# A change to a kernel

A Trainium2 kernel in raw Bass. Each change is traced through the code before it is run; then its result is given, and at the end why.

## The kernel

This version passes the check below. Parts that the changes do not touch are left out, as marked.

~~~python
import math
from contextlib import ExitStack, contextmanager
import concourse.bass as bass
from concourse import mybir
ALU = mybir.AluOpType
ACT = mybir.ActivationFunctionType
F32 = mybir.dt.float32
F32R = mybir.dt.float32r
I32 = mybir.dt.int32
U32 = mybir.dt.uint32
BF16 = mybir.dt.bfloat16
AX_X = mybir.AxisListType.X
P = 128
D = 512
KD = D // P
NODES = 1250
NT = 125
T = NODES // NT
HEADS, DH = 8, 64
LN_EPS = 1e-5
FLOW_EPS = 1e-6
EDGES = 40000
# ... lines 23 to 29 stand in the diff
SLOTS_PER_P = NG * CHUNKS
ONE_HOT = T * BUCKET
FULL = EDGES // P
REST = EDGES - FULL * P
DST = NB * BUCKET
SECTION = 40
SECTIONS = EP // SECTION
BANKS = 4
SIDE = (3, 6)
SIDE_IN_ATTEND = {0: ((6, "turn"),), 1: ((6, 0),), 3: ((6, 1), (7, "turn")), 5: ((7, 0),), 7: ((7, 1), (8, "turn"))}
SIDE_BEHIND_ATTEND = ((8, 0), (8, 1), (9, "turn"))
SIDE_IN_FF = {2: ((9, 0),), 4: ((9, 1),)}
BANK = SECTION // BANKS
EXPERTS_0 = 16
EXPERTS = 8
DFF = 2048
GCN = 128
SLOT_TILES = (2 * NODES + EXPERTS * (P - 1)) // P
class Steps:
    def __init__(self, engine, semaphore):
        self.engine, self.semaphore = engine, semaphore
        self.before, self.done, self.round, self.per_round = 0, 0, None, 0
    def count(self):
        if self.round is None:
            return self.before + self.done
        return self.round * self.per_round + (self.before + self.done)
    def step(self, instruction):
        instruction.then_inc(self.semaphore, 1)
        self.done += 1
    def settle(self):
        self.engine.wait_ge(self.semaphore, self.count())
    def link(self, instruction):
        self.step(instruction)
        self.settle()
    @contextmanager
    def rounds(self, n, per_round):
        self.before, self.done = self.before + self.done, 0
# ... lines 67 to 70 left out
        self.before, self.done, self.round = self.before + n * per_round, 0, None
# ... lines 72 to 91 left out
def in_turn(first, third, n, ways):
    for t in range(n + 2):
        if t < n:
            first(t, t % ways)
        if t >= 2:
            third(t - 2, (t - 2) % ways)
def nothing(t, u):
    pass
def is_tile(t, n):
    return isinstance(t, int) and t == n
def tile(a, t):
    return a[0:NT, t, :] if isinstance(t, int) else a[0:NT, bass.ds(t, 1), :].squeeze(1)
def column(a, t):
    return a[0:NT, t:t + 1] if isinstance(t, int) else a[0:NT, bass.ds(t, 1)]
# ... lines 106 to 110 left out
def over_head(a):
    return a.unsqueeze(2).broadcast_to([NT, HEADS, DH])
class Memory:
# ... lines 114 to 121 left out
    def sem(self, name):
        semaphore = self.stack.enter_context(self.nc.semaphore(self.prefix + name))
        self.numbers.append(semaphore.num)
        return semaphore
# ... lines 126 to 131 left out
class Norm:
    def __init__(self, m, name):
# ... lines 134 to 136 left out
        self.var_ready = m.sem(name + "_var_ready")
        self.std_ready = m.sem(name + "_std_ready")
    def tile_stats(self, t):
        return self.stats[0:NT, t, :] if isinstance(t, int) else self.stats[0:NT, bass.ds(t, 1), :].squeeze(1)
# ... lines 141 to 158 left out
        v.scalar_tensor_tensor(var, diff, 0.25, var, ALU.mult, ALU.add).then_inc(self.var_ready, 1)
        steps.engine.wait_ge(self.std_ready, 1 if t is None else t + 1)
        steps.link(v.reciprocal(rstd, std))
        steps.link(v.tensor_tensor(std, rstd, rstd, ALU.mult))
        steps.link(v.tensor_tensor(std, std, var, ALU.mult))
        steps.link(v.tensor_scalar(std, std, -0.5, 1.5, ALU.mult, ALU.add))
        steps.link(v.tensor_tensor(rstd, rstd, std, ALU.mult))
    def root(self, nc, act, t=None):
        act.wait_ge(self.var_ready, 1 if t is None else t + 1)
        std, var = (a[0:NT, :] if t is None else column(a, t) for a in (self.std, self.var))
        nc.scalar.activation(std, var, ACT.Sqrt).then_inc(self.std_ready, 1)
    def apply(self, nc, out, x, t):
        return nc.vector.tensor_scalar(out, x, column(self.mean, t), column(self.rstd, t),
                                       ALU.subtract, ALU.mult)
class Positions:
    def __init__(self, nc, m, qkv, work, work2, turned, mixed_w, k_sum, q_sum, kv_t, banks):
        flat = qkv[:].rearrange("p a t d -> p (a t d)")
        half = NB * EP // 2
        self.hot = flat[:, 0:half].bitcast(BF16).rearrange("p (b e) -> p b e", b=NB)
        self.base_row = flat[0:2, half:2 * half].bitcast(BF16).rearrange("p (b e) -> p b e", b=NB)
        self.chosen = flat[:, 2 * half:2 * half + NB * SECTION].rearrange("p (j b e) -> p j b e", j=BANKS, b=NB)
        pieces = []
        for buffer in (work[:].rearrange("p u d -> p (u d)"), work2[:].rearrange("p u d -> p (u d)"),
                       turned[:].rearrange("p u k n -> p (u k n)")):
            pieces += [buffer[:, i * EP:(i + 1) * EP] for i in range(3)]
        self.src_i, self.dst_i, self.bucket_i, self.low_i = (p.bitcast(I32) for p in pieces[:4])
        self.weight, self.low, self.block, self.src_f, self.rank = pieces[4:9]
        self.fill = mixed_w[:].rearrange("p k d -> p (k d)")[:, 0:SLOTS_PER_P * 4].rearrange("p (s f) -> p s f", f=4)
        self.high_r = m.sb("high_r", [P, EP], F32R)
        self.bucket = m.sb("bucket", [P, EP], BF16)
        self.before, self.ones = m.sb("before_h", [P, P], BF16), m.sb("ones_h", [P, P], BF16)
        self.zeros = m.sb("zeros", [P, D])
        self.records, self.edge_slot = m.sb("records", [P, EP, 4]), m.sb("edge_slot", [P, EP], U32)
        self.ones_e, self.ends, self.base = self.rank[0:NB], k_sum[0:NB, 0:EP], q_sum[0:NB, 0:EP]
        self.base_i = kv_t[0:NB].rearrange("p k n -> p (k n)")[:, 0:EP].bitcast(I32)
# ... lines 194 to 200 stand in the diff
        self.ps_first, self.ps_table = banks[0:NB, 1, 0:1], banks[0:1, 2, 0:NG]
        names = ("padded dst_loaded loaded made filled zeroed hot_made totalled grouped offset past_made tabled base_made base_stored "
                 "base_loaded placed taken slots_made chain")
        self.s = {n: m.sem("po_" + n) for n in names.split()}
    def section(self, a, n, j):
        at = n * SECTION + j * BANK
        return a[:, :, at:at + BANK]
    def load(self, sp, A, g):
        s = self.s
        for to, name, arrived in ((self.dst_i, "dst", s["dst_loaded"]), (self.src_i, "src", s["loaded"]),
                                  (self.weight, "edge_weight", s["loaded"])):
            sp.dma_start(to[:, 0:FULL], A[name][0:FULL * P].rearrange("(p e) -> p e", e=FULL)).then_inc(arrived, 16)
            if name == "dst":
                sp.wait_ge(s["padded"], 3)
            sp.dma_start(to[0:REST, FULL:FULL + 1], A[name][FULL * P:EDGES].rearrange("(p e) -> p e", e=1)).then_inc(arrived, 16)
        for cut in ROW_CUTS:
            sp.dma_start(g.x[cut], A["x"].rearrange("(t p) d -> p t d", p=NT)[cut]).then_inc(g.x_loaded, 16)
        sp.wait_ge(s["made"], 1)
        sp.dma_start(g.sorted_edges.rearrange("(p s) f -> p s f", p=P), self.fill).then_inc(s["filled"], 16)
    def constants(self, nc, pool, g):
        s = self.s
        nc.gpsimd.memset(self.fill, -1.0).then_inc(s["made"], 1)
        nc.gpsimd.memset(self.ones[:], 1.0).then_inc(s["made"], 1)
        nc.gpsimd.memset(g.ones[:], 1.0).then_inc(s["made"], 1)
        pool.wait_ge(s["made"], 3)
        nc.gpsimd.affine_select(out=self.before[:], in_=self.ones[:], compare_op=ALU.is_gt, fill=0.0, base=0,
                                pattern=[[1, P]], channel_multiplier=-1).then_inc(s["made"], 1)
        nc.gpsimd.affine_select(out=g.before[:], in_=g.ones[:], compare_op=ALU.is_gt, fill=0.0, base=0,
                                pattern=[[1, P]], channel_multiplier=-1).then_inc(s["made"], 1)
        nc.gpsimd.iota(g.iota[:], pattern=[[1, ONE_HOT]], base=0, channel_multiplier=0,
                       allow_small_or_imprecise_dtypes=True).then_inc(s["made"], 1)
        nc.gpsimd.memset(g.ident[:], 0.0).then_inc(s["made"], 1)
        pool.wait_ge(s["made"], 7)
        nc.gpsimd.affine_select(out=g.ident[:], in_=g.ident[:], compare_op=ALU.not_equal, fill=1.0, base=0,
# ... lines 235 to 237 left out
    def scatter(self, nc, pool, g):
        s = self.s
        pool.wait_ge(s["filled"], 16)
        for n in range(SECTIONS):
            pool.wait_ge(s["slots_made"], n + 1)
            for e in range(n * SECTION, min((n + 1) * SECTION, FULL + 1)):
                rows = P if e < FULL else REST
                nc.gpsimd.indirect_dma_start(
                    g.sorted_edges, bass.IndirectOffsetOnAxis(ap=self.edge_slot[0:rows, e:e + 1], axis=0),
                    self.records[0:rows, e, :], None).then_inc(g.scattered, 16)
        pool.wait_ge(g.scattered, 16 * (FULL + 1))
    def mark(self, nc, dve, c):
        s, v, r = self.s, nc.vector, slice(0, P)
        v.memset(self.dst_i[:, FULL:EP], DST).then_inc(s["padded"], 1)
        v.memset(self.src_i[:, FULL:EP], 0).then_inc(s["padded"], 1)
        v.memset(self.weight[:, FULL:EP], 0.0).then_inc(s["padded"], 1)
        dve.wait_ge(s["dst_loaded"], 32)
        c.link(v.tensor_scalar(self.bucket_i[r], self.dst_i[r], 5, None, ALU.logical_shift_right))
        c.link(v.tensor_copy(self.bucket[r], self.bucket_i[r]))
        for b in range(NB):
            last = v.tensor_scalar(self.hot[r, b, :], self.bucket[r], float(b), None, ALU.is_equal)
        last.then_inc(s["hot_made"], 1)
    def record(self, nc, dve, c, g):
        s, v, r = self.s, nc.vector, slice(0, P)
        records, block, src_f = self.records, self.block, self.src_f
        c.step(v.memset(block, 0.0))
        c.step(v.memset(self.ones_e, 1.0))
        c.step(v.tensor_scalar(self.low_i[r], self.dst_i[r], BUCKET - 1, None, ALU.bitwise_and))
        dve.wait_ge(s["loaded"], 64)
        c.step(v.tensor_copy(self.high_r[r], self.weight[r]))
        c.link(v.tensor_copy(src_f[r], self.src_i[r]))
        c.step(v.tensor_copy(self.low[r], self.low_i[r]))
        c.step(v.tensor_copy(records[r, :, 2], self.high_r[r]))
        c.step(v.tensor_tensor(records[r, :, 3], self.weight[r], self.high_r[r], ALU.subtract))
        for n in range(1, T):
            c.link(v.scalar_tensor_tensor(block[r], src_f[r], float(NT * n), block[r], ALU.is_ge, ALU.add))
        c.step(v.scalar_tensor_tensor(records[r, :, 0], block[r], -float(NT), src_f[r], ALU.mult, ALU.add))
        c.link(v.scalar_tensor_tensor(records[r, :, 1], block[r], float(BUCKET), self.low[r], ALU.mult, ALU.add))
    def bases(self, nc, dve, c, g):
        s, v = self.s, nc.vector
        dve.wait_ge(s["totalled"], 1)
# ... lines 279 to 285 stand in the diff
        c.link(v.tensor_scalar(self.first[:], self.ps_first, float(GROUP), None, ALU.mult))
        c.link(v.scalar_tensor_tensor(self.base, self.ends, self.first[:, 0:1], self.ps_total, ALU.add, ALU.subtract))
        c.link(v.tensor_copy(self.base_i, self.base))
        c.link(v.tensor_scalar(self.base_i, self.base_i, 255, None, ALU.bitwise_and))
        c.link(v.tensor_copy(self.base_h[:, 1, :], self.base_i))
        v.tensor_tensor(self.base_h[:, 0, :], self.base, self.base_h[:, 1, :], ALU.subtract).then_inc(s["base_made"], 1)
        v.tensor_scalar(self.past, g.iota[0:NB, 0:NG], self.last[:, 0:1], None, ALU.is_ge).then_inc(s["past_made"], 1)
        dve.wait_ge(s["tabled"], 1)
        c.link(v.tensor_scalar(self.table, self.ps_table, float(NB - 1), float(BUCKET), ALU.min, ALU.mult))
        v.tensor_copy(g.group_offset[0:1, :], self.table).then_inc(s["taken"], 2)
    def move_bases(self, act, cell):
        s = self.s
        act.wait_ge(s["base_made"], 1)
        act.dma_start(cell.rearrange("h (b e) -> b h e", b=NB), self.base_h[:]).then_inc(s["base_stored"], 16)
        act.wait_ge(s["base_stored"], 16)
        act.dma_start(self.base_row.rearrange("h b e -> h (b e)"), cell).then_inc(s["base_loaded"], 16)
    def ranks(self, nc, dve, c, g):
        s, v, r = self.s, nc.vector, slice(0, P)
        for n in range(SECTIONS):
            at = slice(n * SECTION, (n + 1) * SECTION)
            dve.wait_ge(s["placed"], n + 1)
            hot = self.hot[r, :, at].rearrange("p b (j e) -> p j b e", j=BANKS)
            ps = self.ps[r, n % 2, :, 0:NB * BANK].rearrange("p j (b e) -> p j b e", b=NB)
            c.step(v.tensor_tensor(self.chosen[r], ps, hot, ALU.mult))
            c.settle()
            rank = self.rank[r, at]
            v.reduce_sum(rank.rearrange("p (j e) -> p j e", j=BANKS), self.chosen[r].rearrange("p j b e -> p j e b"),
                         AX_X).then_inc(s["taken"], 1)
            dve.wait_ge(s["taken"], n + 3)
            rank_i, low = self.slot_i[r, 0, :], self.slot_i[r, 1, :]
            c.link(v.tensor_copy(rank_i, rank))
            c.step(v.tensor_scalar(low, rank_i, P - 1, None, ALU.bitwise_and))
            c.link(v.tensor_scalar(rank_i, rank_i, 7, None, ALU.logical_shift_right))
            v.scalar_tensor_tensor(self.edge_slot[r, at], low, float(SLOTS_PER_P), rank_i,
                                   ALU.mult, ALU.add).then_inc(s["slots_made"], 1)
            dve.wait_ge(s["slots_made"], n + 1)
    def count(self, pe, g):
# ... lines 323 to 325 left out
        for e in range(EP):
# ... lines 327 to 329 left out
        pe.matmul(self.ps_first, g.before[0:NB, 0:NB], self.groups[:], start=True, stop=True).then_inc(s["offset"], 1)
        pe.wait_ge(s["past_made"], 1)
        pe.matmul(self.ps_table, g.ones[0:NB, 0:1], self.past, start=True, stop=True).then_inc(s["tabled"], 1)
        pe.wait_ge(s["base_loaded"], 16)
        for n in range(SECTIONS):
            pe.wait_ge(s["taken"], n + 1 if n > 1 else 2)
            for j in range(BANKS):
                out = self.ps[0:P, n % 2, j, 0:NB * BANK].rearrange("p (b e) -> p b e", b=NB)
# ... lines 338 to 340 left out
class Shared:
    def __init__(self, nc, stack):
# ... lines 343 to 345 left out
        self.before, self.iota = m.sb("before", [P, P]), m.sb("iota", [P, ONE_HOT])
# ... lines 347 to 349 left out
        self.group_offset = m.sb("group_offset", [1, NG], I32)
        self.x_loaded = m.sem("x_loaded")
        self.scattered, self.rows_scattered = m.sem("scattered"), m.sem("rows_scattered")
        self.low_gathered, self.gathered = ([m.sem(f"{n}{t}") for t in range(T)] for n in ("low_gathered", "gathered"))
        self.slot_tiles = SLOT_TILES + 2
        self.edge_base = nc.dram_tensor("edge_base", (2, NB * EP), BF16).ap()
        self.neighbour = nc.dram_tensor("neighbour", (NODES, D), F32).ap()
        self.own = nc.dram_tensor("own", (NODES, D), F32).ap()
        self.sorted_edges = nc.dram_tensor("sorted_edges", (NG * GROUP, 4), F32).ap()
        self.slot_rows = nc.dram_tensor("slot_rows", (self.slot_tiles * P, D), F32).ap()
        self.slot_out = nc.dram_tensor("slot_out", ((SLOT_TILES + 1) * P, D), F32).ap()
def load_matrix(sp, buffer, matrix, arrived):
    sp.dma_start(buffer[:], matrix.rearrange("(k p) n -> p k n", p=P)).then_inc(arrived, 16)
def load_row(sp, buffer, vector, arrived):
    sp.dma_start(buffer[:], vector.partition_broadcast(P)).then_inc(arrived, 16)
class Cut:
    def __init__(self, arena):
        self.arena, self.used = arena, 0
    def take(self, *shape):
        size = math.prod(shape)
        part = self.arena[:, self.used:self.used + size]
        self.used += size
        if len(shape) == 1:
            return part
        if len(shape) == 2:
            return part.rearrange("p (a b) -> p a b", a=shape[0])
        return part.rearrange("p (a b c) -> p a b c", a=shape[0], b=shape[1])
def flow_attention(nc, A, g, arena):
    with ExitStack() as stack:
# ... lines 379 to 385 left out
        kv_t, k_sum, q_sum, b2 = cut.take(KD, P), cut.take(D), cut.take(D), cut.take(D)
        assert cut.used <= 2 * T * DST
# ... lines 388 to 391 left out
        after = Cut(arena[:, 2 * T * DST + T * D:])
# ... lines 393 to 405 left out
        positions = Positions(nc, m, qkv, work, work2, turned, mixed_w, k_sum, q_sum, kv_t, banks[:])
        names = ("weights in_ready turned_out turned_ready q_done k_done v_done q_out k_out v_out q_ready k_ready "
# ... lines 408 to 410 left out
                 "cleared act_cleared d_in d_turned d_ready d_done d_out f_in f_turned f_ready h_done h_ready f_done f_out chain")
        s = {n: m.sem(n) for n in names.split()}
# ... lines 413 to 419 left out
        def _(sp):
# ... lines 421 to 438 left out
            sp.dma_start(g.slot_rows.rearrange("(n p) d -> p n d", p=P),
                         positions.zeros[:].unsqueeze(1).broadcast_to([P, g.slot_tiles, D])).then_inc(positions.s["zeroed"], 16)
            sp.dma_start(g.slot_out.rearrange("(n p) d -> p n d", p=P),
                         positions.zeros[:].unsqueeze(1).broadcast_to([P, SLOT_TILES + 1, D])).then_inc(positions.s["zeroed"], 16)
            for t in range(T):
                for i, to in enumerate((g.neighbour, g.own)):
                    sp.wait_ge(s["side_copied"], 2 * t + i + 1)
                    for cut in ROW_CUTS:
                        sp.dma_start(to[tile_rows(cut, t)], side_out[cut, 2 * (t % 2) + i, :]).then_inc(s[f"side_stored{t % 2}"], 16)
# ... lines 448 to 463 left out
        def _(dve):
            v = nc.vector
            c = Steps(dve, s["chain"])
# ... lines 467 to 487 left out
            def add_bias(name, ps, to, t):
                dve.wait_ge(s[name + "_done"], t + (3 if name == "v" else 1))
                v.tensor_tensor(tile(to, t), out(ps), rows["b" + name][r, :], ALU.add).then_inc(s[name + "_out"], 1)
            def add_to_sums(t):
                for name, of, total in (("q", q, q_sum), ("k", k, k_sum)):
# ... lines 493 to 510 left out
            def softened(ps, to):
                c.step(v.tensor_scalar(to[:], ps, FLOW_EPS, None, ALU.add))
            def dots(sink_to, source_to):
                with c.rounds(T // 2, 8) as j:
                    for u in range(2):
                        t = j * 2 + u
                        for buf, a, b_, to in ((work, q, k_sum, sink_to), (work2, k, q_sum, source_to)):
                            c.step(v.scalar_tensor_tensor(buf[r, u, :], tile(a, t), FLOW_EPS, b_[r, :], ALU.add, ALU.mult))
                    c.settle()
                    for u in range(2):
                        t = j * 2 + u
                        for buf, to in ((work, sink_to), (work2, source_to)):
                            c.step(v.reduce_sum(tile(to, t), heads(buf[r, u, :]), AX_X))
# ... lines 524 to 527 left out
            softened(ps_k, k_sum)
            softened(ps_q, q_sum)
# ... lines 530 to 543 left out
            softened(ps_k, k_sum)
            softened(ps_q, q_sum)
# ... lines 546 to 561 left out
            c.step(v.tensor_tensor(sink[r], sink[r], e_sum[r, :].unsqueeze(1).broadcast_to([NT, T, HEADS]), ALU.mult))
# ... lines 563 to 608 left out
        def _(act):
# ... lines 610 to 612 left out
            def copy_turned(done, ready, used, t, u):
                act.wait_ge(done, t + 3)
                act.wait_ge(used, t + 1)
# ... lines 616 to 618 left out
            def sigmoids(t, u):
                for name, to in (("q", q), ("k", k)):
                    act.wait_ge(s[name + "_out"], t + 2)
                    nc.scalar.activation(tile(to, t), tile(to, t), ACT.Sigmoid).then_inc(s[name + "_ready"], 1)
# ... lines 623 to 642 left out
            def clear(part):
                n = part.shape[1] // D
                nc.scalar.copy(part.rearrange("p (n d) -> p n d", n=n),
                               positions.zeros[:].unsqueeze(1).broadcast_to([P, n, D])).then_inc(s["act_cleared"], 1)
            def late_side(t, part):
                if part == "turn":
# ... lines 649 to 652 left out
                if part == 0:
                    act.wait_ge(s[f"side_stored{t % 2}"], 64 * (t // 2))
                act.wait_ge(s["side_done"], 2 * t + part + 1)
                nc.scalar.copy(side_out[0:NT, 2 * (t % 2) + part, :], late_outputs[part][0:NT, :]).then_inc(s["side_copied"], 1)
# ... lines 657 to 660 left out
            behind_mix += [kv_t.rearrange("p k n -> p (k n)"), k_sum, q_sum]
# ... lines 662 to 664 left out
            for t in range(T):
                if t + 1 < T:
                    copy_d(t + 1)
                for part in SIDE_IN_ATTEND.get(t, ()):
                    late_side(*part)
# ... lines 670 to 672 left out
            for part in SIDE_BEHIND_ATTEND:
                late_side(*part)
# ... lines 675 to 682 left out
            for t in range(T):
# ... lines 684 to 686 left out
                for part in SIDE_IN_FF.get(t, ()):
                    late_side(*part)
# ... lines 689 to 697 left out
        def _(pe):
# ... lines 699 to 734 left out
            pe.matmul(ps_q, ones, q_sum[0:NT, :], start=True, stop=True)
            pe.wait_ge(s["k_summed"], T - 1)
            pe.matmul(ps_k, ones, k_sum[0:NT, :], start=True, stop=True).then_inc(s["sums_done"], 1)
# ... lines 738 to 795 left out
            def late_side(t, part):
                if part == "turn":
# ... lines 798 to 803 left out
                pe.wait_ge(s["side_copied"], 2 * t - 1 + part)
                weight, ps = w[("Wq", "Wk")[part]], late_outputs[part]
                for i in range(KD):
                    last = pe.matmul(ps[0:NT, :], late_turned[:, t % 2, i * NT:(i + 1) * NT], weight[:, i, :], start=(i == 0),
                                     stop=(part == 0 and i == KD - 1))
                if part == 1:
# ... lines 810 to 812 left out
            turn_d(0, 0)
            for t in range(T):
                if t + 1 < T:
                    turn_d(t + 1, (t + 1) % 2)
                attend(t, t % 2)
                for part in SIDE_IN_ATTEND.get(t, ()):
                    late_side(*part)
            for part in SIDE_BEHIND_ATTEND:
                late_side(*part)
            pe.wait_ge(s["d_out"], T + 1)
            def ff_up(t, u):
                pe.wait_ge(s["f_ready"], t + 1)
                pe.wait_ge(s["h_ready"], t * 2 + 2)
                for half, ps in enumerate((ps_a, ps_b)):
                    for i in range(KD):
                        last = pe.matmul(ps[:, 0:NT], w1[:, i, half * P:(half + 1) * P], turned[:, u, i, :],
                                         start=(i == 0), stop=(i == KD - 1))
                last.then_inc(s["h_done"], 1)
            def ff_down(t, u):
                pe.wait_ge(s["h_ready"], t * 2 + 4)
                pe.wait_ge(s["f_out"], t + 1)
                for i in range(2):
                    last = pe.matmul(ps_c[0:NT, :], hidden[:, u, i, :], w2[:, i, :], start=(i == 0), stop=(i == 1))
                last.then_inc(s["f_done"], 1)
            turn_f = turn(s["f_in"], s["f_turned"], work)
            turn_f(0, 0)
            for t in range(T):
                ff_up(t, t % 2)
                if t + 1 < T:
                    turn_f(t + 1, (t + 1) % 2)
                if t:
                    ff_down(t - 1, (t - 1) % 2)
                for part in SIDE_IN_FF.get(t, ()):
                    late_side(*part)
            ff_down(T - 1, (T - 1) % 2)
# ... lines 848 to 855 stand in the diff
        to = m.sb("to", [P, BUFS, CHUNKS, ONE_HOT], F32R)
        row, row_high, row_low = (m.sb(n, [P, BUFS, CHUNKS, P], F32R) for n in ("row", "row_high", "row_low"))
        ps = m.psum("ps", [P, BUFS, 2, 512])
# ... lines 859 to 876 stand in the diff
            sp.dma_start(edges[:, 0:cut], sorted_edges[:, 0:cut]).then_inc(first_loaded, 16)
            sp.dma_start(edges[:, cut:], sorted_edges[:, cut:]).then_inc(loaded, 16)
            sp.wait_ge(loaded, 16)
            for cut in ROW_CUTS:
                sp.dma_start(g.xn[cut], g.neighbour.rearrange("(t p) d -> p t d", p=NT)[cut]).then_inc(arrived, 16)
            late = 2 * T * DST + T * D
            load_row(sp, arena[:, late:late + D], A["L0_gnn_gamma"], arrived)
            sp.dma_start(arena[0:EXPERTS_0, late + 2 * D:late + 3 * D], A["L0_ffn_Wg"]).then_inc(arrived, 16)
            sp.dma_start(x.gate_b[:], A["L0_ffn_bg"].rearrange("(e a) -> e a", a=1)).then_inc(arrived, 16)
            sp.wait_ge(arrived, 80)
        @block.gpsimd
        def _(pool):
            pool.wait_ge(first_loaded, 16)
            def build_rows(t, u):
# ... lines 891 to 904 stand in the diff
            dve.wait_ge(first_loaded, 16)
            def build_columns(t, u):
                if t == FIRST:
# ... lines 908 to 916 stand in the diff
                                    else g.group_offset[0:1, bass.ds(t, 1)], min_val=0, max_val=DST - BUCKET)
                dve.wait_ge(used, t + (BUFS + 1))
                dve.wait_ge(added, t + BUFS)
                part = totals[:, :, :, bass.ds(at, BUCKET)]
                v.tensor_tensor(part, part, ps[:, u, :, 0:ONE_HOT].rearrange("p m (b n) -> p m b n", b=T), ALU.add).then_inc(added, 1)
            in_turn(build_columns, add, NG, BUFS)
            dve.wait_ge(added, NG + BUFS)
            for b in range(T):
                own = weights[0:NT, b, b * NT:(b + 1) * NT]
                last = v.tensor_tensor(own, own, g.ident[0:NT, 0:NT], ALU.add)
            last.then_inc(chain, 1)
            dve.wait_ge(chain, 1)
        @block.scalar
        def _(act):
            act.wait_ge(first_loaded, 16)
            def scale(t, u):
                if is_tile(t, FIRST):
                    act.wait_ge(loaded, 16)
# ... lines 935 to 943 stand in the diff
        def _(pe):
            pe.sem_inc(used, BUFS)
            pe.sem_inc(added, BUFS)
            def product(t, u):
                pe.wait_ge(columns_made, t + 1)
                pe.wait_ge(added, t + 1)
                pe.wait_ge(rows_made, t + 1)
# ... lines 951 to 957 stand in the diff
                                     stop=(c == CHUNKS - 1))
                last.then_inc(used, 1)
            staggered(Steps(pe, chain), 0, nothing, product, nothing, NG, BUFS)
FT = DFF // P
FC = DFF // D
HALF = KD * DFF
class Experts:
    def __init__(self, nc, A, stack, arena):
        m = Memory(nc, stack, "ex_")
        self.up, self.down = A["L1_ffn_W1"], A["L1_ffn_W2"]
        self.weights = arena
        self.b1, self.turned = m.sb("b1", [P, EXPERTS * FT]), m.sb("turned", [P, KD, P])
        self.ends, self.low_end = m.sb("ends", [P, EXPERTS], I32), m.sb("low_end", [P, 1], I32)
        self.gate_b = m.sb("gate_b", [EXPERTS_0, 1])
        self.ln_g, self.ln_b = m.sb("ln_g", [P, KD]), m.sb("ln_b", [P, KD])
        self.expert_of, self.buffer_of = m.sb("expert_of", [P, SLOT_TILES], I32), m.sb("buffer_of", [P, SLOT_TILES], I32)
        self.loaded = {(u, part): m.sem(f"loaded{u}_{part}") for u in range(2) for part in ("up", "down")}
    def load(self, sp, e, u):
        up, down = (w[e] if isinstance(e, int) else w[bass.ds(e, 1)].squeeze(0) for w in (self.up, self.down))
        at = 2 * u * HALF
        sp.dma_start(self.weights[:, at:at + HALF].rearrange("p (k f) -> p k f", k=KD),
                     up.rearrange("(k p) f -> p k f", p=P)).then_inc(self.loaded[u, "up"], 16)
        sp.dma_start(self.weights[:, at + HALF:at + 2 * HALF].rearrange("p (f d) -> p f d", f=FT),
                     down.rearrange("(f p) d -> p f d", p=P)).then_inc(self.loaded[u, "down"], 16)
ROOT_SEED = float(0x5F3759DF)
def inverse_square_root(v, c, out, value, half_i, y, off):
    c.link(v.tensor_scalar(half_i, value.bitcast(I32), 1, None, ALU.logical_shift_right))
    c.link(v.tensor_scalar(y.bitcast(I32), half_i, -1.0, ROOT_SEED, ALU.mult, ALU.add))
    for constant in (3.0, 12.0, 768.0):
        c.link(v.tensor_tensor(off, y, value, ALU.mult))
        c.link(v.tensor_tensor(off, off, y, ALU.mult))
        c.link(v.scalar_tensor_tensor(y, off, -constant, y, ALU.add, ALU.mult))
    c.link(v.tensor_scalar(out, y, -1.0 / 8192, None, ALU.mult))
class Scalars:
    def __init__(self, m, name):
# ... lines 993 to 1005 left out
    def one_root(self, v, c, t):
        value, y, off, half_i = (a[0:NT, 0:1] for a in (self.value, self.y, self.off, self.half_i))
        c.link(v.tensor_scalar(value, self.both[0:NT, t, 1:2], LN_EPS, None, ALU.add))
        c.link(v.tensor_scalar(half_i, value.bitcast(I32), 1, None, ALU.logical_shift_right))
# ... lines 1010 to 1029 left out
TURNS = ([("gate_w", 0)] + [("gate", t) for t in range(T)] + [("b1", 0)] + [("ln", t) for t in range(T)]
         + [("value", 0), ("value", 1), ("value", 2)]
         + [turn for t in range(T) for turn in ((("value", t + 3), ("row", t)) if t + 3 < T else (("row", t),))])
TURN = {key: n for n, key in enumerate(TURNS)}
def scatter_rows(nc, g, choices):
    for i in choices:
        n, t = divmod(i, T)
        nc.gpsimd.indirect_dma_start(
            g.slot_rows, bass.IndirectOffsetOnAxis(ap=g.slots[0:NT, n, t:t + 1], axis=0),
            g.xn[0:NT, t, :], None).then_inc(g.rows_scattered, 16)
def turned_in(nc, out, turned, x):
    for k in range(KD):
        last = nc.scalar.activation(out[:, k, :], turned[:, k, :], ACT.Identity, bias=x.ln_b[:, k:k + 1], scale=x.ln_g[:, k:k + 1])
    return last
def nodes(nc, A, g, x, arena, weights, counts, h):
    with ExitStack() as stack:
        m = Memory(nc, stack, "no_")
        def at(first, *shape):
            size = math.prod(shape)
            part = arena[:, first:first + size]
            if len(shape) == 2:
                return part.rearrange("p (a b) -> p a b", a=shape[0])
            return part
# ... lines 1053 to 1064 left out
        past = sums[:, 800:800 + SLOT_TILES * EXPERTS].rearrange("p (s e) -> p s e", e=EXPERTS)
# ... lines 1066 to 1071 left out
        scaled, turned_row, b1_rows, conv_spread = kw, qw, both[:, 0:P], both[:, P:2 * P]
# ... lines 1073 to 1082 left out
        qk, q_sum, k_sum, sink, alloc, comp, scale, tmp = small
# ... lines 1084 to 1094 left out
        names = ("own_in lin_in qkv_in rest_in tail_in half_summed weight_summed summed degrees weight_degrees product_done taken "
                 "ec_ready ec_normed turned_out moved_out gate_done logits scored shifted_ready chosen fetched odds_ready gate_ready "
                 "spread_ready row_done row_ready y_done y_taken ln_ready pooled q_done k_done v_done conv_done q_out k_out v_out conv_out "
                 "q_ready k_ready dotted comp_in comp_ready expert_in0 expert_in1 expert_in2 expert_in3 roots_ready dinv_spread dinv_moved agg_done agg_out value_ready out_done out_taken h_ready lifted rows_made "
                 "logits_done order_ready picked counted odds_in odds2_ready slots_ready marked first_turned "
                 "chain")
        s = {n: m.sem(n) for n in names.split()}
# ... lines 1102 to 1108 left out
        def _(sp):
# ... lines 1110 to 1127 left out
            for k in range(KD):
                sp.dma_start(expert[:, k, :], A["L0_ffn_We"][bass.ds(e, 1)].squeeze(0)[k * P:(k + 1) * P, :]).then_inc(s[f"expert_in{k}"], 16)
            sp.dma_start(be, A["L0_ffn_be"][bass.ds(e, 1)].squeeze(0).partition_broadcast(P)).then_inc(s["fetched"], 16)
# ... lines 1131 to 1136 left out
            sp.wait_ge(s["rows_made"], T)
# ... lines 1138 to 1163 left out
        def _(act):
            def evacuate(key, to, bank):
                n = TURN[key]
                act.wait_ge(s["turned_out"], n + 1)
                nc.scalar.copy(to, bank).then_inc(s["moved_out"], 1)
            evacuate(("gate_w", 0), gate_t, turn_bank(("gate_w", 0))[:, 0:KD * EXPERTS_0].rearrange("p (k e) -> p k e", k=KD))
            def ec_normal(t):
# ... lines 1171 to 1173 left out
                nc.scalar.activation(normed[r, t % 2, :], tile(g.x, t), ACT.Identity, bias=column(n1.lift, t),
                                     scale=n1.rstd(t)).then_inc(s["ec_normed"], 1)
# ... lines 1176 to 1202 left out
            def row_out(t):
                if t >= 2:
                    act.wait_ge(s["logits_done"], t - 1)
                act.wait_ge(s["turned_out"], TURN["row", t] + 1)
                turned_in(nc, turned_row[:, t % 2, 0:KD * NT].rearrange("p (k n) -> p k n", k=KD),
                          turn_bank(("row", t))[:, 0:KD * NT].rearrange("p (k n) -> p k n", k=KD), x).then_inc(s["moved_out"], 1)
            def lift(t):
                act.wait_ge(s["h_ready"], t + 1)
                nc.scalar.activation(tile(g.xn, t), tile(g.x, t), ACT.Identity, bias=column(shift, t),
                                     scale=n1.second(t)).then_inc(s["rows_made"], 1)
                nc.scalar.activation(tile(g.x, t), tile(g.x, t), ACT.Identity, bias=column(n1.lift, t),
                                     scale=column(whole, t)).then_inc(s["lifted"], 1)
# ... lines 1215 to 1227 left out
        def _(dve):
            v = nc.vector
            c = Steps(dve, s["chain"])
# ... lines 1231 to 1300 left out
            def add_biases(t):
                for name, bank, bias, to in (("q", 1, bq, qw[r, t % 2, :]), ("k", 2, bk, kw[r, t % 2, :]),
                                             ("v", 3, bv, tile(g.xn, t))):
                    dve.wait_ge(s[name + "_done"], t + 1)
                    v.tensor_tensor(to, banks[r, bank, :], bias[r], ALU.add).then_inc(s[name + "_out"], 1)
                dve.wait_ge(s["conv_done"], t + 1)
                v.tensor_scalar(conv[r, t, :], banks[r, 6, 0:GCN], column(g.dinv, t), None, ALU.mult).then_inc(s["conv_out"], 1)
            def dots(t):
                u = t % 2
                dve.wait_ge(s["q_ready"], t + 1)
                c.step(v.reduce_sum(tile(q_sum, t), heads(qw[r, u, :]), AX_X))
                dve.wait_ge(s["k_ready"], t + 1)
                c.step(v.reduce_sum(tile(k_sum, t), heads(kw[r, u, :]), AX_X))
# ... lines 1314 to 1329 left out
            c.link(v.tensor_tensor(tmp[r], q_sum[r], k_sum[r], ALU.add))
# ... lines 1331 to 1333 left out
            for ours, theirs, to in ((q_sum, k_sum, alloc), (k_sum, q_sum, comp)):
                c.link(v.scalar_tensor_tensor(tmp[r], theirs[r], eps, qk[r], ALU.mult, ALU.add))
                c.link(v.tensor_tensor(tmp[r], tmp[r], sink[r], ALU.mult))
                c.link(v.scalar_tensor_tensor(to[r], ours[r], eps, tmp[r], ALU.mult, ALU.add))
                c.link(v.tensor_scalar(to[r], to[r], DH * eps * eps + eps, None, ALU.add))
# ... lines 1339 to 1344 left out
            c.link(v.scalar_tensor_tensor(scale[r], comp[r], float(D), qk[r], ALU.mult, ALU.mult))
            c.link(v.tensor_tensor(scale[r], scale[r], sink[r], ALU.mult))
            c.link(v.tensor_tensor(scale[r], scale[r], alloc[r], ALU.mult))
            def value(t):
                if t >= 2:
                    dve.wait_ge(s["turned_out"], TURN["value", t - 2] + 1)
                v.tensor_tensor(heads(scaled[r, t % 2, :]), heads(tile(g.xn, t)), over_head(tile(scale, t)),
# ... lines 1352 to 1378 left out
            c.link(v.tensor_tensor(logits[r], banks[r, 6, 0:T * EXPERTS].rearrange("p (t e) -> p t e", t=T),
                                   router_b[r, :].unsqueeze(1).broadcast_to(all_), ALU.add))
            numbers = g.iota[r, 0:EXPERTS].unsqueeze(1).broadcast_to(all_)
            for n in range(2):
                c.link(v.tensor_reduce(top[n][r, :], logits[r], AX_X, ALU.max))
                c.link(v.tensor_tensor(equal[r], logits[r], top[n][r, :].unsqueeze(2).broadcast_to(all_), ALU.is_equal))
                c.link(v.scalar_tensor_tensor(place[r], equal[r], -float(EXPERTS), numbers, ALU.mult, ALU.add))
                c.link(v.tensor_reduce(least[r, :], place[r], AX_X, ALU.min))
                c.link(v.tensor_tensor(pick[n][r], place[r], least[r, :].unsqueeze(2).broadcast_to(all_), ALU.is_equal))
# ... lines 1388 to 1397 left out
            c.link(v.tensor_scalar(in_tiles_i[:], in_tiles_i[:], 7, None, ALU.logical_shift_right))
# ... lines 1399 to 1403 left out
            c.link(v.tensor_tensor(slot[r], up_to[r].rearrange("p e t -> p t e"), first_slot[r, :].unsqueeze(1).broadcast_to(all_), ALU.add))
# ... lines 1405 to 1412 left out
            for t in range(T):
                v.tensor_scalar(marks[r, t, :], g.iota[r, 0:P], column(least, t), None, ALU.is_equal).then_inc(s["marked"], 1)
            c.link(v.tensor_tensor(first_low[r, :], chosen_slot[0][r, :], chosen_slot[1][r, :], ALU.is_lt))
            tiles = [P, SLOT_TILES, EXPERTS]
            c.link(v.tensor_tensor(past, ends[:].unsqueeze(1).broadcast_to(tiles),
                                   g.iota[:, 0:SLOT_TILES].unsqueeze(2).broadcast_to(tiles), ALU.is_le))
            c.link(v.reduce_sum(tile_expert[:], past, AX_X))
# ... lines 1420 to 1440 left out
        def _(pe):
# ... lines 1442 to 1446 left out
            def arrived(key):
# ... lines 1448 to 1468 left out
            def gate(t):
                arrived(("gate", t))
# ... lines 1471 to 1512 left out
            for t in range(T):
                last = pe.matmul(banks[:, 1 + t // KD, t % KD * NT:(t % KD + 1) * NT], column(g.dinv, t).broadcast_to([NT, P]),
# ... lines 1515 to 1524 left out
            def project(t):
# ... lines 1526 to 1529 left out
                arrived(("ln", t))
# ... lines 1531 to 1556 left out
            def value_turn(t):
                pe.wait_ge(s["value_ready"], t + 1)
                turn_tile(("value", t), scaled[r, t % 2, :])
            def output(t):
                arrived(("value", t))
# ... lines 1562 to 1567 left out
            def score(t):
                arrived(("row", t))
# ... lines 1570 to 1579 left out
            for t in range(T):
# ... lines 1581 to 1584 left out
                pe.wait_ge(s["rows_made"], t + 1)
                turn_tile(("row", t), tile(g.xn, t))
# ... lines 1587 to 1603 left out
def expert_tiles(nc, A, g, x):
    with ExitStack() as stack:
# ... lines 1606 to 1612 left out
        names = ("weights_ready rows_loaded rows_turned rows_ready up_done hidden_ready tiles_done y_out y_stored finished low_done low_scaled low_added b2_in"
                 " all_done high_scaled high_added marked marks_turned marks_ready last_done summed out_stored")
        s = {n: m.sem(n) for n in names.split()}
# ... lines 1616 to 1620 left out
        def entry(engine, table, t, most):
            return engine.value_load(table[0:1, bass.ds(t, 1)], min_val=0, max_val=most)
# ... lines 1623 to 1631 left out
        def _(sp):
# ... lines 1633 to 1635 left out
            with sp.Fori(0, EXPERTS // 2 - 1) as j:
                for u in range(2):
                    last_tile = sp.value_load(x.ends[0:1, bass.ds(j * 2 + u, 1)], min_val=0, max_val=SLOT_TILES)
# ... lines 1639 to 1646 left out
        def _(pool):
            def announce(e):
                for part in ("up", "down"):
                    pool.wait_ge(x.loaded[e % 2, part], 16 * (e // 2 + 1))
# ... lines 1651 to 1661 left out
            for t in range(T):
                nc.gpsimd.indirect_dma_start(
                    g.xn[0:NT, t, :], None, g.slot_out,
                    bass.IndirectOffsetOnAxis(ap=g.from_slots[0:NT, 0, t:t + 1], axis=0)).then_inc(g.low_gathered[t], 16)
            for t in range(T):
                pool.wait_ge(g.low_gathered[t], 16)
                nc.gpsimd.tensor_scalar(g.xn[0:NT, t, :], g.xn[0:NT, t, :], g.gates[0:NT, 0, t:t + 1], None,
                                        ALU.mult).then_inc(s["low_scaled"], 1)
                pool.wait_ge(s["low_scaled"], t + 1)
# ... lines 1671 to 1675 left out
            for t in range(T):
                nc.gpsimd.indirect_dma_start(
                    g.xn[0:NT, t, :], None, g.slot_out,
                    bass.IndirectOffsetOnAxis(ap=g.from_slots[0:NT, 1, t:t + 1], axis=0)).then_inc(g.gathered[t], 16)
# ... lines 1680 to 1684 left out
        def _(dve):
# ... lines 1686 to 1692 left out
            for t in range(T):
                nc.vector.tensor_scalar(marks[0:NT, t, :], g.iota[0:NT, 0:P], g.in_last[0:NT, t:t + 1], g.gates[0:NT, 1, t:t + 1],
                                        ALU.is_equal, ALU.mult).then_inc(s["marked"], 1)
            dve.wait_ge(s["b2_in"], 16)
            with used_tiles(dve) as t:
# ... lines 1698 to 1701 left out
                nc.vector.tensor_tensor(y[:], ps_y[:], b2[:, bass.ds(e, 1), :].squeeze(1), ALU.add).then_inc(s["y_out"], 1)
# ... lines 1703 to 1708 left out
        def _(act):
            def load_rows(t):
                act.dma_start(rows_in[:], in_rows[bass.ds(t, 1)].squeeze(0)).then_inc(s["rows_loaded"], 16)
            with used_tiles(act) as t:
                e = entry(act, x.expert_of, t, EXPERTS - 1)
                act.wait_ge(s["y_out"], t + 1)
                act.dma_start(out_rows[bass.ds(t, 1)].squeeze(0), y[:]).then_inc(s["y_stored"], 16)
                act.wait_ge(s["tiles_done"], t + 1)
                for f in range(FC):
                    act.wait_ge(s["up_done"], t * FC + (f + 1))
                    for i in range(KD):
                        last = nc.scalar.activation(hidden_t[:, f * KD + i, :], ps_h[:, f % 2, i, :],
                                                    ACT.Gelu, bias=x.b1[:, bass.ds(e * FT + (f * KD + i), 1)])
# ... lines 1722 to 1725 left out
            for t in range(T):
                act.wait_ge(g.gathered[t], 16)
                nc.scalar.activation(g.xn[0:NT, t, :], g.xn[0:NT, t, :], ACT.Copy,
                                     scale=g.gates[0:NT, 1, t:t + 1]).then_inc(s["high_scaled"], 1)
# ... lines 1730 to 1744 left out
        def _(pe):
# ... lines 1746 to 1754 left out
            with used_tiles(pe) as t:
# ... lines 1756 to 1771 left out
                for f in range(FC):
# ... lines 1773 to 1775 left out
                    for i in range(f * KD, (f + 1) * KD):
                        last = pe.matmul(ps_y[:], hidden_t[:, i, :],
                                         x.weights[:, bass.ds(buffer * (2 * HALF) + (HALF + i * D), D)],
# ... lines 1779 to 1825 left out
~~~

## The check

Each version is built for the chip and then run in the instruction-level simulator with its race detector on. The run must end, and the outputs must be finite and agree with the reference within bounds. A version can fail by a data race, a semaphore race, a deadlock, NaN or inf, wrong values, a read of memory that it has not written, or a refusal by the build. The simulator fills memory that was never written with NaN and refuses most reads of bytes that still belong to an earlier tile.

## Change 1, to the kernel above

~~~diff
--- before.py
+++ after.py
@@ -23,7 +23,7 @@
 EP = EDGES // NT
 BUCKET = 32
 NB = -(-NODES // BUCKET)
-GROUP = 512
+GROUP = 256
 NG = (EDGES + NB * (GROUP - 1)) // GROUP
 NG += NG % 2
 CHUNKS = GROUP // P
@@ -194,7 +194,8 @@
         self.base_h = m.sb("base_h", [NB, 2, EP], BF16)
         self.groups, self.groups_i, self.first, self.last = (
             m.sb("groups", [NB, 1]), m.sb("groups_i", [NB, 1], I32), m.sb("first", [NB, 1]), m.sb("last", [NB, 1]))
-        self.past, self.table = k_sum[0:NB, EP:EP + NG], q_sum[0:1, EP:EP + NG]
+        behind = 2 * half + NB * SECTION
+        self.past, self.table = flat[0:NB, behind:behind + NG], flat[0:1, behind + NG:behind + 2 * NG]
         self.slot_i = m.sb("slot_i", [P, 2, SECTION], I32)
         self.ps = banks.rearrange("p (u j) n -> p u j n", u=2)
         self.ps_total = banks[0:NB, 0, 0:EP]
@@ -279,7 +280,7 @@
         c.link(v.tensor_tensor_scan(self.ends, self.ones_e, self.ps_total, 0.0, ALU.mult, ALU.add))
         c.link(v.tensor_scalar(self.groups[:], self.ends[:, EP - 1:EP], float(GROUP - 1), None, ALU.add))
         c.link(v.tensor_copy(self.groups_i[:], self.groups[:]))
-        c.link(v.tensor_scalar(self.groups_i[:], self.groups_i[:], 9, None, ALU.logical_shift_right))
+        c.link(v.tensor_scalar(self.groups_i[:], self.groups_i[:], 8, None, ALU.logical_shift_right))
         v.tensor_copy(self.groups[:], self.groups_i[:]).then_inc(s["grouped"], 1)
         dve.wait_ge(s["offset"], 1)
         c.step(v.tensor_tensor(self.last[:], self.ps_first, self.groups[:], ALU.add))
@@ -848,8 +849,7 @@
             pe.wait_ge(s["h_ready"], T * 2 + 2)
 def adjacency(nc, A, g, x, arena):
     BUFS = 4
-    POOL_LOW = 1
-    FIRST = 6
+    FIRST = 12
     with ExitStack() as stack:
         m = Memory(nc, stack, "ad_")
         edges = m.sb("edges", [P, SLOTS_PER_P, 4])
@@ -859,18 +859,12 @@
         ps_w, ps_c = ps[:, :, 0, :], ps[:, :, 1, :]
         totals = arena[:, 0:2 * T * DST].rearrange("p (m b n) -> p m b n", m=2, b=T)
         weights = totals[:, 0]
-        first_loaded, loaded, columns_made, rows_made, scaled, low_scaled, used, added, chain, arrived = (m.sem(n) for n in (
-            "first_loaded", "loaded", "columns_made", "rows_made", "scaled", "low_scaled", "used", "added", "chain", "arrived"))
+        first_loaded, loaded, columns_made, rows_made, scaled, used, added, chain, arrived = (m.sem(n) for n in (
+            "first_loaded", "loaded", "columns_made", "rows_made", "scaled", "used", "added", "chain", "arrived"))
         block = stack.enter_context(nc.Block(no_gpsimd_drain=True))
         def field(t, c, f):
             s = t * CHUNKS + c
             return edges[:, s, f:f + 1] if isinstance(s, int) else edges[:, bass.ds(s, 1), f:f + 1].squeeze(1)
-        def pool_rows(t):
-            return 3 - t % 2
-        def over_columns(t, n, f):
-            s = t * CHUNKS + (CHUNKS - n)
-            part = edges[:, s:s + n, f] if isinstance(s, int) else edges[:, bass.ds(s, n), f]
-            return part.unsqueeze(2).broadcast_to([P, n, P])
         @block.sync
         def _(sp):
             sorted_edges, cut = g.sorted_edges.rearrange("(p s) f -> p s f", p=P), FIRST * CHUNKS
@@ -891,14 +885,11 @@
                 if t == FIRST:
                     pool.wait_ge(loaded, 16)
                 pool.wait_ge(used, t + 1)
-                for c in range(pool_rows(t)):
+                for c in range(CHUNKS):
                     last = nc.gpsimd.tensor_scalar(row[:, u, c, :], g.iota[:, 0:P], field(t, c, 0), None, ALU.is_equal)
                 last.then_inc(rows_made, 1)
-            def scale_low(t, u):
-                pool.wait_ge(columns_made, t + 1)
-                nc.gpsimd.tensor_tensor(row_low[:, u, CHUNKS - POOL_LOW:], row[:, u, CHUNKS - POOL_LOW:].bitcast(F32),
-                                        over_columns(t, POOL_LOW, 3), ALU.mult).then_inc(low_scaled, 1)
-            in_turn(build_rows, scale_low, NG, BUFS)
+            for t in range(NG):
+                build_rows(t, t % BUFS)
         @block.vector
         def _(dve):
             v = nc.vector
@@ -908,9 +899,7 @@
                     dve.wait_ge(loaded, 16)
                 dve.wait_ge(used, t + 1)
                 for c in range(CHUNKS):
-                    v.tensor_scalar(to[:, u, c, :], g.iota[:], field(t, c, 1), None, ALU.is_equal)
-                for c in range(pool_rows(t), CHUNKS):
-                    last = v.tensor_scalar(row[:, u, c, :], g.iota[:, 0:P], field(t, c, 0), None, ALU.is_equal)
+                    last = v.tensor_scalar(to[:, u, c, :], g.iota[:], field(t, c, 1), None, ALU.is_equal)
                 last.then_inc(columns_made, 1)
             def add(t, u):
                 at = dve.value_load(g.group_offset[0:1, t:t + 1] if isinstance(t, int)
@@ -935,9 +924,8 @@
                 act.wait_ge(rows_made, t + 1)
                 act.wait_ge(columns_made, t + 1)
                 for c in range(CHUNKS):
-                    last = nc.scalar.activation(row_high[:, u, c, :], row[:, u, c, :].bitcast(F32), ACT.Copy, scale=field(t, c, 2))
-                    if c < CHUNKS - POOL_LOW:
-                        nc.scalar.activation(row_low[:, u, c, :], row[:, u, c, :].bitcast(F32), ACT.Copy, scale=field(t, c, 3))
+                    nc.scalar.activation(row_high[:, u, c, :], row[:, u, c, :].bitcast(F32), ACT.Copy, scale=field(t, c, 2))
+                    last = nc.scalar.activation(row_low[:, u, c, :], row[:, u, c, :].bitcast(F32), ACT.Copy, scale=field(t, c, 3))
                 last.then_inc(scaled, 1)
             staggered(Steps(act, chain), 0, nothing, scale, nothing, NG, BUFS)
         @block.tensor
@@ -951,7 +939,6 @@
                 for c in range(CHUNKS):
                     pe.matmul(ps_c[:, u, 0:ONE_HOT], row[:, u, c, :], to[:, u, c, :], start=(c == 0), stop=(c == CHUNKS - 1))
                 pe.wait_ge(scaled, t + 1)
-                pe.wait_ge(low_scaled, t + 1)
                 for c in range(CHUNKS):
                     pe.matmul(ps_w[:, u, 0:ONE_HOT], row_high[:, u, c, :], to[:, u, c, :], start=(c == 0), stop=False)
                     last = pe.matmul(ps_w[:, u, 0:ONE_HOT], row_low[:, u, c, :], to[:, u, c, :], start=False,
~~~

### Trace

1. The hunks in order.
 - `GROUP` 512 to 256. `CHUNKS`, `NG`, `SLOTS_PER_P`, `sorted_edges`, `fill`, `group_offset`, `edges`, `to` and `row*` are resized.
 - `past` and `table` move from `k_sum`/`q_sum` to the tail of `flat` (qkv).
 - The shift on `groups_i` goes from 9 to 8.
 - `POOL_LOW` is removed, and `FIRST` goes from 6 to 12.
 - Semaphore `low_scaled`, `pool_rows` and `over_columns` are removed.
 - Pool builds every `row` chunk; `scale_low` and `in_turn` are gone there.
 - DVE builds only `to`; `columns_made` hangs on the last `to` write.
 - ScalarE writes `row_high` and `row_low` for all chunks; `scaled` hangs on the last `row_low`.
 - TensorE loses its `low_scaled` wait.

2. Constants. EP = 320, NB = 40, DST = 1280, ONE_HOT = 320. Old NG = (40000+40·511)//512 = 118. New NG = (40000+40·255)//256 = 50200//256 = 196, already even. CHUNKS = 2 and SLOTS_PER_P = 392. Can the buckets need more than 196 groups? The sum of ceil(n/256) is at most (40000+10200)/256 = 196.09, so 196 suffices. `sorted_edges` has 196·256 = 50176 rows = 128·392, which matches both its rearrange and `fill`. `fill` takes 392·4 = 1568 columns of `mixed_w`, fewer than the former 1888.

3. Group arithmetic. `groups` = (count+255)>>8 is the ceiling by 256. `first` = `ps_first`·`GROUP` uses the constant. Does the bf16 split of the base still hold? `base_i & 255` keeps 8 bits, exact in bf16. The remainder is a multiple of 256 with quotient at most 196, also 8 bits. The old base reached 60416, so the range shrank.

4. Slot mapping. Slot s goes to row (s & 127)·392 + (s >> 7). Group g, slots 256g to 256g+255, lands in columns 2g and 2g+1. `field` reads `t * CHUNKS + c` = 2t, 2t+1. For t = 0 the columns are 0, 1; for t = 100 they are 200, 201; for t = 195 they are 390, 391, the last. The largest row is 127·392+391 = 50175, in bounds and exact in fp32. Padding records of -1 match no iota value, so they give zero rows and columns.

5. New place of `past` and `table`. half = 40·320//2 = 6400. `hot` is 0..6400, `base_row` 6400..12800, `chosen` 12800..14400. `behind` = 14400, so `past` is 14400..14596 on partitions 0..39 and `table` is 14596..14792 on partition 0. These overlap none of the three. The old place would have ended at 320+196 = 516 of 512, which explains the move. Does the range fit qkv? With three parts of T·D = 5120 it holds 15360. The shape line is left out, but `chosen` already reaches 14400, above the 10240 of two parts.

6. Could another writer touch 14400..14792 in this phase? In the third part, tile 8 covers 10240+8·512 = 14336 to 14848, so both new pieces lie inside that tile. `chosen` already occupies its first 64 columns on all partitions through the last `ranks` section, so a V value for tile 8 stored earlier would be overwritten there. The printed V writer is `add_bias`, on DVE. This closes what can be seen; the order of the omitted DVE lines is not visible.

7. Life of the two pieces. DVE writes all 196 columns of `past` from `g.iota[0:NB, 0:NG]` (iota has 320) and increments `past_made`. TensorE waits `past_made` 1, reads, and increments `tabled`. DVE waits `tabled` 1, then links the write of `table`; the copy to `group_offset` adds 2 to `taken`. Section 0 waits `taken` at 0+3 after its own +1, so the copy is complete before later DVE work. `chosen` does not overlap either piece, so an in-flight read is safe. `ps_table` is 196 fp32 in one bank. Both operands are SBUF, and the matmul output is PSUM.

8. Offsets. `past[b,g]` is g ≥ end of bucket b; the column sum is the bucket number, capped at 39 and multiplied by 32, at most 1248 = DST - BUCKET. The `value_load` bound holds for unused groups too.

9. First load. `cut` = 12·2 = 24 columns, as 6·4 was. Pool and DVE read column 24 first at t = 12 and wait `loaded` there with integer t. ScalarE tests `is_tile(t, FIRST)`; if `staggered` (left out) passes a register at 12, the wait is not emitted. Does ScalarE then read too early? It still waits `rows_made` 13 and `columns_made` 13, whose increments follow `pool.wait_ge(loaded, 16)` and the DVE one. The order is transitive, so that case closes.

10. Row buffers. Pool at t waits `used` ≥ t+1. `used` starts at 4, so t = 0..3 pass, t = 4 needs product 0, and t = 195 needs product 191. Does product 0 cover ScalarE's reads of `row`? Product waits `scaled` t+1 before its last matmul, so yes. Both Pool chunks are separate writes, with the increment on the second. The Trainium skill says consecutive Pool instructions are no barrier between cores, but completion needs all eight, and each core takes its share in order. When the second is complete, every core has passed the first. No Pool instruction reads what the other wrote.

11. `row_low` and `row_high`. ScalarE is now the sole writer. At t it waits `rows_made` t+1; that came after Pool's `used` ≥ t+1, hence after product t-4 read the same buffer. The Trainium skill gives ScalarE a strict FIFO, and `last` is now the last `row_low` write, issued after all others, so `scaled` covers all four writes. With `low_scaled` removed, does TensorE see `row_low[…, 1]` unordered? `pe.wait_ge(scaled, t + 1)` stands before the weight matmuls, so this closes.

12. `to` buffers. DVE writes chunks 0 and 1 and increments once on chunk 1. DVE at t waits `used` t+1, so product t-4 has read `to[u]`. TensorE waits `columns_made` t+1 and `rows_made` t+1 before its first matmul. Neither Pool nor TensorE now depends on a DVE row write, and no reference to a deleted name remains in the printed adjacency code.

13. Hang check. DVE runs build 0, 1, 2, add 0, build 3, add 1. Add 0 needs `used` 5 = product 0, which needs rows 0, columns 0, scale 0 and `added` 1 (initially 4). Build 100 needs product 96; add 96 follows build 98, and product 100 needs `added` 101 = add 96. Add 195 needs `used` 200 = 4+196 and `added` 199 = 4+195. The closing wait is `NG + BUFS` = 200. Every count meets.

14. PSUM. `ps` is [P,4,2,512] fp32, eight banks. `ps_c[u]` and `ps_w[u]` are separate banks. Each group starts at c = 0 and stops at c = 1; the weight group has four matmuls with one start. DVE reads bank pair u after product t, and product t+4 waits `added` t+5 = add t. No collision.

15. End of block. With `no_gpsimd_drain=True`, could Pool still be busy? Its last rows are awaited by TensorE through `rows_made` 196, and DVE waits for the final add. Nothing of Pool's is unaccounted for.

16. Loop helper. ScalarE and TensorE pass `NG, BUFS` to `staggered`, whose body is left out. 118 mod 4 = 2, while 196 mod 4 = 0. Whether a peeled head or tail depends on that remainder cannot be read; the helper is called with n and the number of ways, and no printed line restricts them. SBUF use in adjacency shrinks: `edges` is smaller, and `to` and `row*` halve.

17. Weighing. No printed line yields a fault. The riskiest new access is `past`/`table` in the tail of qkv; it is closed by the disjoint ranges of step 5, `dve.wait_ge(s["tabled"], 1)` and the `taken` wait of 3. The removed `low_scaled` order is replaced by `scaled` on the last `row_low`. The residual risk is the unseen `staggered` and the omitted DVE lines. The forecast is that the version passes.

Verdict before the run: it passes the check (chance of passing: 85 in 100).

### Result

The version passed the check. It also gave the right result on a Trainium2 chip.

## Why change 1 passed

A near version was refused by the build:

~~~text
IndexError: slice (Some(320), Some(516), None) for dimension 1 is out of range [0, 512] for [128, 512]
  line 1809, in kernel: program(nc, A)
  line 1787, in program: flow_attention(nc, A, g, arena)
  line 406, in flow_attention: positions = Positions(nc, m, qkv, work, work2, turned, mixed_w, k_sum, q_sum, kv_t, banks[:])
  line 197, in __init__: self.past, self.table = k_sum[0:NB, EP:EP + NG], q_sum[0:1, EP:EP + NG]
~~~

From that version to this one:

~~~diff
--- before.py
+++ after.py
@@ -195,5 +195,6 @@
         self.groups, self.groups_i, self.first, self.last = (
             m.sb("groups", [NB, 1]), m.sb("groups_i", [NB, 1], I32), m.sb("first", [NB, 1]), m.sb("last", [NB, 1]))
-        self.past, self.table = k_sum[0:NB, EP:EP + NG], q_sum[0:1, EP:EP + NG]
+        behind = 2 * half + NB * SECTION
+        self.past, self.table = flat[0:NB, behind:behind + NG], flat[0:1, behind + NG:behind + 2 * NG]
         self.slot_i = m.sb("slot_i", [P, 2, SECTION], I32)
         self.ps = banks.rearrange("p (u j) n -> p u j n", u=2)
~~~

The easiest place to break was the room for `past` and `table`. With `GROUP = 256`, `NG` becomes 50200 // 256 = 196. The near version kept `k_sum[0:NB, EP:EP + NG]`, which is columns 320 to 516 of a 512-column buffer. The build says exactly that: "slice (Some(320), Some(516), None)" is out of range for "[128, 512]". The rule comes from the message.

This version puts both at `behind` = 12800 + 1600 = 14400, so `past` is 14400 to 14596 and `table` 14596 to 14792. `hot`, `base_row` and `chosen` end at 6400, 12800 and 14400, so nothing overlaps. `past_made` and `tabled` order the write of `past`, its matmul and the write of `table`.

The group arithmetic moves together: the shift by 8 matches the new `GROUP`, and 196 groups cover the worst split of 40000 edges over 40 buckets. In the product, the dropped `pe.wait_ge(low_scaled, t + 1)` loses nothing. ScalarE now writes every `row_low` chunk, and `last.then_inc(scaled, 1)` hangs on the last of them. The Trainium skill's page on PSUM calls ScalarE's queue strict FIFO, and `pe.wait_ge(scaled, t + 1)` precedes the matmuls that read it.

The trace in hindsight. The forecast was right. Step 5 decided it: it computed the old end as 516 of 512, the near version's very message, and placed the new pieces clear of `chosen`. Steps 2, 3 and 11 close the group count, the shift and the removed wait. Steps 6 and 16 left doubts on left-out lines: the DVE order around V tile 8, and the body of `staggered` with 196 groups. Step 9 closed its own case through `rows_made` and `columns_made`. The pass settles these for the simulator, and the chip gave the right result in its run. The qkv shape in step 5 was an inference from `chosen`, and the accepted slice up to 14792 agrees with it.

To carry over. When a change to a group size raises a count such as `NG`, recompute the end of every slice cut to that count inside a borrowed buffer, and check that a moved piece misses its live neighbours. When a wait is removed, check that the remaining semaphore hangs on the last write it must now cover.
